# A change to a kernel

A Trainium2 kernel in raw Bass. Each change is traced through the code before it is run; then its result is given, and at the end why.

## The inputs

From the reference program:

~~~python
kernel_name = 'mk_gnn_preln_d4_gnn_r8_8a4b7c'
~~~

The reference program's inputs, by name, type and shape:

~~~text
x: float32 [6250, 48]
src: int32 [200000]
dst: int32 [200000]
edge_attr_40: float32 [200000, 40]
edge_weight: float32 [200000]
node_type_119: int32 [6250]
node_vec: float32 [6250]
L0_gnn_Wq: float32 [4, 48, 48]
L0_gnn_gq: float32 [4, 48]
L0_gnn_bq: float32 [4, 48]
L0_gnn_Wk: float32 [4, 48, 48]
L0_gnn_gk: float32 [4, 48]
L0_gnn_bk: float32 [4, 48]
L0_gnn_Wm: float32 [4, 48, 48]
L0_gnn_Wu: float32 [4, 96, 48]
L0_gnn_go: float32 [4, 48]
L0_gnn_bo: float32 [4, 48]
L0_gnn_F1W: float32 [40, 48]
L0_gnn_F1b: float32 [48]
L0_gnn_F2W: float32 [48, 48]
L0_gnn_F2b: float32 [48]
L0_gnn_gn: float32 [48]
L0_gnn_bn: float32 [48]
L0_gnn_emb: float32 [119, 32]
L0_gnn_adapt: float32 [32, 32]
L1_gnn_w_rel1: float32 [48, 48]
L1_gnn_w_root1: float32 [48, 48]
L1_gnn_b1: float32 [48]
L1_gnn_w_rel2: float32 [48, 48]
L1_gnn_w_root2: float32 [48, 48]
L1_gnn_b2: float32 [48]
L2_gnn_W1: float32 [48, 40]
L2_gnn_b1: float32 [48]
L2_gnn_W2: float32 [48, 48]
L2_gnn_b2: float32 [48]
L2_gnn_emb: float32 [119, 32]
L2_gnn_adaptW: float32 [32, 32]
L2_gnn_gamma: float32 [48]
L2_gnn_beta: float32 [48]
L3_gnn_W: float32 [48, 48]
L3_gnn_b: float32 [48]
~~~

## The kernel

This version passes the check below. Parts that the changes do not touch are left out, as marked.

~~~python
from contextlib import ExitStack
import concourse.bass as bass
from concourse import mybir
F32 = mybir.dt.float32
BF16 = mybir.dt.bfloat16
I32 = mybir.dt.int32
ALU = mybir.AluOpType
ACT = mybir.ActivationFunctionType
AX = mybir.AxisListType
ACT_ENGINE, PE_ENGINE, DVE_ENGINE = (mybir.EngineType.Activation, mybir.EngineType.PE, mybir.EngineType.DVE)
P = 128
N = 6250
E = 200000
H = 48
R = 40
G = 32
L = 4
CUT = 6.0
PI = 3.141592653589793
NB = -(-N // P)
LAST = N - (NB - 1) * P
GT = 2
GS = GT * P
RING = 16
R8 = 8
NG = -(-((E + NB * (GS - 1)) // GS) // RING) * RING
NT = NG * GT
PAD = 255.0
# ... lines 29 to 34 stand in the diff
TG, TA, TC = H + 1 + G, 2 * H + 2, H + 1
BIG = 1.0e30
NB7 = 7
W96 = 2 * H
PS_PAD = 64
LAYER_CHAIN = 32
# ... lines 41 to 47 stand in the diff
    def __call__(self, ins):
        self.n += 1
        ins.then_inc(self.sem, 1)
        self.eng.wait_ge(self.sem, self.base + self.n)
def again(eng, sem, base, g, ring):
# ... lines 53 to 59 stand in the diff
            return {}
        nc, kind, row = blocks
        _, regs = nc.values_load_multi_w_load_instructions(
            row[0:1, bass.ds(first, count)], engines=(kind,), min_val=0, max_val=NB - 1,
            skip_runtime_bounds_check_because="VectorE clamps it")
        return regs
    def turn(k, u, regs, at):
        for lag, f in steps:
            if not isinstance(k, int) or 0 <= k - lag < NG:
                b = () if blocks is None else (regs[u - lag + at],)
                f(k - lag, (u - lag) % RING, *b)
# ... lines 71 to 77 stand in the diff
    if depth:
        regs = load(NG - R8, R8)
        for u in range(depth):
            turn(NG + u, u, regs, R8)
def build(nc, a, out):
    ctx = ExitStack()
    with ctx:
        def sb(name, shape, dt=F32):
            return ctx.enter_context(nc.sbuf_tensor(name, shape, dt))
        def sem(name):
            return ctx.enter_context(nc.semaphore(name))
# ... lines 89 to 100 stand in the diff
        tabs = sb("table_stage", [P, NB * TA])
        acc = sb("acc", [P, NB * TC])
        qt = sb("q_turned", [P, NB * P])
        emb = sb("emb_nodes", [P, NB * G])
        mult = sb("mult", [P, NB])
# ... lines 106 to 111 left out
        idx_d = sb("idx_by_dst", [P, NT + 2 * RING], I32)
        key_s = sb("key_by_src", [P, NT])
        cut_w = sb("cutoff", [P, NT])
        key_d = sb("key_by_dst", [P, NT])
# ... lines 116 to 122 stand in the diff
        nothot = ring[:, 0:4 * P].bitcast(BF16)
        prob = ring[:, 512:512 + 4 * GS]
        probt = ring[:, 1536:1536 + 4 * GS]
        kturn = ring[:, 2560:2560 + 4 * GS]
# ... lines 127 to 131 left out
        hcut = ring[:, 2048:2048 + R8 * GT * H]
        msg = ring[:, 2816:2816 + R8 * GT * TC]
        eat = ring[:, 3600:3600 + 4 * GS]
        ebt = ring[:, 4624:4624 + 4 * GS]
        hid = ring[:, 5648:5648 + 4 * GS]
# ... lines 137 to 149 stand in the diff
        src_i = acc[0:EP, 0:ET].bitcast(I32)
        dst_i = tabs[0:EP, 2 * ET:3 * ET].bitcast(I32)
        row_s = xs[0:EP, 0:ET].bitcast(I32)
        row_d = idx_d[0:EP, 0:ET]
        bf, t1 = z[0:EP, 0:ET], z[0:EP, ET:2 * ET]
# ... lines 155 to 157 left out
        gf, incl, base = sb("gf", [P, NB]), sb("incl", [P, NB]), sb("base", [P, NB])
# ... lines 159 to 170 left out
        lpar = sb("layer_vec", [P, L * 6 * H])
        lcur = sb("layer_cur", [P, 6 * H])
        wqk = sb("wqk", [H, L * W96])
        wqk_c = sb("wqk_c", [H, W96])
# ... lines 175 to 183 stand in the diff
        def blocks(t, w):
            return t[:, 0:NB * w].rearrange("p (b c) -> p b c", c=w)
        def ringv(t, n, w):
            return t.rearrange("p (s t c) -> p s t c", s=n, c=w)
# ... lines 188 to 200 stand in the diff
            "ints_loaded", "params_loaded", "nodes_loaded", "nodes_zeroed"))
        consts_ready, iota_ready, cols_ready = sem("consts_ready"), sem("iota_ready"), sem("cols_ready")
        counts_ready, sums_ready = sem("counts_ready"), sem("sums_ready")
        rows_placed, pairs_placed = sem("rows_placed"), sem("pairs_placed")
        rec_loaded = [sem(f"rec_loaded{u}") for u in range(2)]
        rec_staged = sem("rec_staged")
        scattered = [sem(f"scattered{u}") for u in range(2)]
        pair_staged = [sem(f"pair_staged{u}") for u in range(2)]
        pair_scattered = [sem(f"pair_scattered{u}") for u in range(2)]
        chunk_loaded = [sem(f"chunk_loaded{u}") for u in range(2)]
        chunk_used = sem("chunk_used")
        pairs_loaded = sem("pairs_loaded")
        emb_gathered = sem("emb_gathered")
        emb_used = sem("emb_used")
        wmu_made, wmu_copied, wmu_moved = sem("wmu_made"), sem("wmu_copied"), sem("wmu_moved")
        node_done = sem("node_done")
        ln_var, ln_std = sem("ln_var"), sem("ln_std")
        rec_parts, x_cleared, tabs_free = sem("rec_parts"), sem("x_cleared"), sem("tabs_free")
        angle_ready, cosine_done, degree_ready, degree_root = (sem(s) for s in (
            "angle_ready", "cosine_done", "degree_ready", "degree_root"))
        x_ready = sem("x_ready")
        proj_t, proj_evac, proj_mm, proj_out = (sem(s) for s in ("proj_t", "proj_evac", "proj_mm", "proj_out"))
        turn_t, turn_evac = sem("turn_t"), sem("turn_evac")
        table_ready, table_stored = sem("table_ready"), sem("table_stored")
        idx_staged = sem("idx_staged")
        gathered = [sem(f"gathered{s}") for s in range(RING)]
# ... lines 227 to 233 stand in the diff
        out_stored = sem("out_stored")
        def hold(eng, name, *waits):
            for s, v in waits:
                eng.wait_ge(s, v)
                eng.sem_inc(tick[name], 1)
        block = ctx.enter_context(nc.Block())
        @block.sync
        def _(sp):
# ... lines 242 to 247 stand in the diff
                         ("b1", "L1_gnn_b1"), ("b2", "L1_gnn_b2"), ("b3", "L3_gnn_b")):
                par(vec[n][:, :], a[k].partition_broadcast(P))
            lp = lpar[:, :].rearrange("p (l k c) -> p l k c", l=L, c=H)
            for j, k in enumerate(("gq", "gk", "bq", "bk", "go", "bo")):
# ... lines 252 to 254 left out
            par(wq3[:, :, H:W96], a["L0_gnn_Wk"].rearrange("l k c -> k l c"))
            par(ww[0:H, :].rearrange("p (l c) -> p l c", l=L), a["L0_gnn_Wu"][:, 0:H, :].rearrange("l k c -> k l c"))
            par(wub.rearrange("p (l c) -> p l c", l=L), a["L0_gnn_Wu"][:, H:W96, :].rearrange("l k c -> k l c"))
            par(wm_t.rearrange("p (l c) -> p l c", l=L), a["Wm_t"].rearrange("l k c -> k l c"))
# ... lines 259 to 268 stand in the diff
            par(w3[:, :], a["L3_gnn_W"])
            sp.wait_ge(nodes_zeroed, 2)
            for dst, src in ((mult, a["node_vec"]), (ztype, a["node_type_119"])):
                sp.dma_start(dst[:, 0:NB - 1], src[0:(NB - 1) * P].rearrange("(b p) -> p b", p=P), allow_slow_non_contiguous=True).then_inc(nodes_loaded, 16)
                sp.dma_start(dst[0:LAST, NB - 1:NB], src[(NB - 1) * P:N].rearrange("(p k) -> p k", k=1)).then_inc(nodes_loaded, 16)
            sp.wait_ge(pads_ready, 1)
# ... lines 275 to 281 stand in the diff
            def load_ea(i, u):
                if not (isinstance(i, int) and i == 0):
                    sp.wait_ge(scattered[u], i * (16 * SU))
                sp.dma_start(stage[0:EP, u, :, 0:R], ea[:, bass.ds(i * (2 * SU) + u * SU, SU), :]).then_inc(rec_loaded[u], 16)
            sp.wait_ge(node_done, 1)
            for u in range(2):
                load_ea(0, u)
# ... lines 289 to 300 stand in the diff
            for u in range(2):
                sp.wait_ge(scattered[u], SI * SU * 16)
            for c in range(NT // XT):
# ... lines 304 to 338 stand in the diff
            sp.dma_start(out[(NB - 1) * P:N, :], xs3[0:LAST, NB - 1, :]).then_inc(out_stored, 16)
            sp.wait_ge(out_stored, 32)
        @block.gpsimd
        def _(pool):
            pool.iota(ioi, pattern=[[1, NG]], base=0, channel_multiplier=0).then_inc(iota_ready, 1)
# ... lines 344 to 347 left out
            pool.memset(mult[:, :], 1.0).then_inc(nodes_zeroed, 1)
# ... lines 349 to 356 left out
            def gather_emb(table):
                for b in range(NB):
                    pool.indirect_dma_start(out=emb3[:, b, :], out_offset=None, in_=table,
                                            in_offset=bass.IndirectOffsetOnAxis(ap=ztype[:, b:b + 1], axis=0)).then_inc(emb_gathered, 16)
            pool.wait_ge(nodes_loaded, 64)
            gather_emb(a["L0_gnn_emb"])
            def scatter(i, u):
                hold(pool, "pool", (rec_loaded[u], (i + 1) * 16), (rec_staged, i * 2 + u + 1))
                for j in range(SU):
                    pool.indirect_dma_start(out=rec_rows, out_offset=bass.IndirectOffsetOnAxis(ap=stage_i[0:EP, u, j:j + 1], axis=0),
                                            in_=stage[0:EP, u, j, :], in_offset=None).then_inc(scattered[u], 16)
            pool.wait_ge(pads_stored, 16 * (NT // PS_PAD))
            for u in range(2):
                scatter(0, u)
            with pool.Fori(1, SI) as i:
                for u in range(2):
# ... lines 373 to 388 stand in the diff
                    n = base + 1 if isinstance(g, int) and g < RING else base + g - RING + 2
                    hold(pool, "pool", (idx_staged, n))
# ... lines 391 to 398 stand in the diff
            gather_emb(a["L2_gnn_emb"])
            gather(tab_c, TC, L + 1)
            gather(tab_c, TC, L + 2)
            gather(tab_g, TG, L + 3)
# ... lines 403 to 405 left out
        def got_ea(pass_no, g, s):
            return (pass_no * (NG // R8) + 1) * 16 + (g - s % R8) * (16 // R8)
        @block.scalar
        def _(act):
            def put(i, u):
                if not (isinstance(i, int) and i == 0):
                    hold(act, "act", (scattered[u], i * (16 * SU)))
                cols = bass.ds(i * (2 * SU) + u * SU, SU)
                act.activation(stage_i[0:EP, u, :], row_s[:, cols], ACT.Copy).then_inc(rec_parts, 1)
                act.activation(stage[0:EP, u, :, C_W], w_e[:, cols], ACT.Copy).then_inc(rec_parts, 1)
                act.activation(stage[0:EP, u, :, C_KEY], krel_e[:, cols], ACT.Copy).then_inc(rec_parts, 1)
                act.activation(stage[0:EP, u, :, C_IDX], oth_e[:, cols], ACT.Copy).then_inc(rec_parts, 1)
# ... lines 418 to 435 left out
            def project(k):
                b0 = At.proj * NB7
                with act.Fori(0, NB7) as j:
                    act.wait_ge(proj_t, b0 + j + 1)
                    act.activation(xt_sb[0:k, :], ps[0:k, 0:NB7 * P], ACT.Copy).then_inc(proj_evac, 1)
                At.proj = At.proj + 1
            def turned(k):
                b0 = At.turn * NB7
                with act.Fori(0, NB7) as j:
                    hold(act, "act", (turn_t, b0 + j + 1))
                    act.activation(qt[0:k, bass.ds(j * (NB7 * P), NB7 * P)], ps[0:k, 0:NB7 * P], ACT.Copy).then_inc(turn_evac, 1)
# ... lines 447 to 449 left out
            act.activation(cut_w[:, :], cut_w[:, :], ACT.Sin, bias=half_pi[:, 0:1], scale=-PI / CUT).then_inc(cosine_done, 1)
            act.activation(logm[:, :], logm[:, :], ACT.Ln).then_inc(cosine_done, 1)
            def gated(c):
                base = c * NG
# ... lines 454 to 460 stand in the diff
                def silu(g, s):
# ... lines 462 to 470 stand in the diff
                    act.activation(qcur[0:H + 1, r * P:(r + 1) * P], qt[0:H + 1, bass.ds(b * P, P)], ACT.Copy).then_inc(att["q"], 1)
                    act.wait_ge(att["kt"], base + g + 1)
                    act.activation(kturn[0:H + 1, r * GS:(r + 1) * GS], ps_t[0:H + 1, par, 0:GS], ACT.Copy).then_inc(att["kt_evac"], 1)
                def exps(g, s, _):
                    r, par = s % 4, s % 2
                    act.wait_ge(att["rdif"], base + g + 1)
                    act.activation(decay[:, s % R8:s % R8 + 1], rdif[:, s % R8:s % R8 + 1], ACT.Exp).then_inc(att["decay"], 1)
                    act.activation(prob[:, r * GS:(r + 1) * GS], ps_s[:, par, 0:GS], ACT.Exp,
                                   bias=nmn[:, s % R8:s % R8 + 1]).then_inc(att["probs"], 1)
                def back(g, s, _):
                    r, par = s % 4, s % 2
                    act.wait_ge(att["pt"], base + g + 1)
                    again(act, att["agg"], base, g, 4)
                    act.activation(probt[:, r * GS:(r + 1) * GS], ps_p[:, par, 0:GS], ACT.Copy).then_inc(att["pt_evac"], 1)
# ... lines 485 to 513 left out
        def _(pe):
            pe.wait_ge(consts_ready, 7)
            pe.wait_ge(params_loaded, PARAMS * 16)
            for l in range(L):
                last = pe.matmul(ps_s[0:H, 0, l * H:(l + 1) * H], wm_t[:, l * H:(l + 1) * H], wub[:, l * H:(l + 1) * H],
# ... lines 519 to 526 left out
            def turn_blocks(src, j):
                for i in range(NB7):
                    last = pe.transpose(ps[0:W96, i * P:(i + 1) * P], src[:, (j * NB7 + i) * W96:(j * NB7 + i + 1) * W96], ident[:, :])
                return last
            def project(src, k, w, n):
                hold(pe, "pe", (x_ready, At.x + 1))
                b0 = At.proj * NB7
                for j in range(NB7):
                    turn_blocks(src, j).then_inc(proj_t, 1)
                    pe.wait_ge(proj_evac, b0 + j + 1)
                    for i in range(NB7):
                        last = pe.matmul(ps[:, 4 * 512 + i * P:4 * 512 + i * P + n], xt_sb[0:k, i * P:(i + 1) * P], w,
                                         start=True, stop=True)
                    last.then_inc(proj_mm, 1)
                    hold(pe, "pe", (proj_out, b0 + j + 1))
                At.proj, At.x = At.proj + 1, At.x + 1
            def turned(src):
                hold(pe, "pe", (x_ready, At.x + 1))
                b0 = At.turn * NB7
                for j in range(NB7):
                    turn_blocks(src, j).then_inc(turn_t, 1)
                    hold(pe, "pe", (turn_evac, b0 + j + 1))
                At.turn, At.x = At.turn + 1, At.x + 1
            def gated(c, pass_no):
                base = c * NG
# ... lines 552 to 572 stand in the diff
                    for t in range(GT):
                        last = pe.matmul(ps_p[:, par, t * P:(t + 1) * P], ebt[0:G, r * GS + t * P:r * GS + (t + 1) * P],
                                         qt[0:G, bass.ds(b * P, P)], start=True, stop=True)
                    last.then_inc(gate["bil"], 1)
                def second(g, s, _):
# ... lines 578 to 586 stand in the diff
                    pe.wait_ge(gate["msg"], base + g + 1)
                    pe.wait_ge(gate["mj"], base + g + 1)
                    again(pe, gate["acc"], base, g, 2)
# ... lines 590 to 596 stand in the diff
                    par = s % 2
                    pe.wait_ge(att["keys"], base + g + 1)
                    again(pe, att["kt_evac"], base, g, 2)
                    pe.sem_inc(tick["pe"], 1)
                    for t in range(GT):
                        last = pe.transpose(ps_t[0:H + 1, par, t * P:(t + 1) * P], rows4[:, s, t, 0:H + 1], ident[:, :])
                    last.then_inc(att["kt"], 1)
                def scores(g, s):
                    r, par = s % 4, s % 2
                    pe.wait_ge(att["q"], base + g + 1)
                    pe.wait_ge(att["kt_evac"], base + g + 1)
                    pe.wait_ge(att["mask"], base + g + 1)
                    again(pe, att["probs"], base, g, 2)
                    for t in range(GT):
                        pe.matmul(ps_s[:, par, t * P:(t + 1) * P], qcur[0:H + 1, r * P:(r + 1) * P],
                                  kturn[0:H + 1, r * GS + t * P:r * GS + (t + 1) * P], start=True, stop=False)
                        last = pe.matmul(ps_s[:, par, t * P:(t + 1) * P], nothot4[:, r, t, :], neg_i[:, :],
                                         start=False, stop=True)
                    last.then_inc(att["scores"], 1)
                def back(g, s):
# ... lines 617 to 619 left out
                    for t in range(GT):
                        last = pe.transpose(ps_p[:, par, t * P:(t + 1) * P], prob[:, r * GS + t * P:r * GS + (t + 1) * P], ident[:, :])
                    last.then_inc(att["pt"], 1)
                def total(g, s):
# ... lines 624 to 626 left out
                    for t in range(GT):
                        last = pe.matmul(ps_a[:, par, 0:TC], probt[:, r * GS + t * P:r * GS + (t + 1) * P],
# ... lines 629 to 631 left out
            def summed(c, pass_no):
                base = c * NG
                def total(g, s):
# ... lines 635 to 638 left out
                    for t in range(GT):
                        last = pe.matmul(ps_a[:, par, 0:TC], hot4[:, s % R8, t, :], rows4[:, s, t, 0:TC], start=t == 0, stop=t == GT - 1)
# ... lines 641 to 659 left out
            gated(1, L + 3)
            summed(2, L + 4)
            project(z, H, w3[:, :], H)
        @block.vector
# ... lines 664 to 669 stand in the diff
            do(dve.memset(pads, 0.0))
            dve.memset(padv[:, :, C_KEY], PAD).then_inc(pads_ready, 1)
            dve.wait_ge(iota_ready, 1)
            do(dve.tensor_copy(ioc[:, :], ioi[:, 0:P]))
            do(dve.tensor_copy(iog, ioi[0:1, :]))
            def slots(key_i, rel, row, blk, n):
                do(dve.tensor_scalar(t1.bitcast(I32), key_i, 7, None, ALU.logical_shift_right))
                do(dve.tensor_copy(bf, t1.bitcast(I32)))
                do(dve.tensor_scalar(t1.bitcast(I32), key_i, P - 1, None, ALU.bitwise_and))
                do(dve.tensor_copy(rel, t1.bitcast(I32)))
                for c in range(NB):
                    do(dve.tensor_scalar(t1, bf, float(c), None, ALU.is_equal, ALU.add, accum_out=cnt[0:EP, c:c + 1]))
                dve.sem_inc(counts_ready, 1)
                dve.wait_ge(sums_ready, n + 1)
                do(dve.tensor_scalar(gi[:, :], ps_p[:, 0, 0:NB], float(GS - 1), None, ALU.add))
                do(dve.tensor_scalar(gi[:, :], gi[:, :], 8, None, ALU.logical_shift_right))
                do(dve.tensor_copy(gf[:, :], gi[:, :]))
                do(dve.tensor_tensor_scan(incl[:, :], gf[:, :], zero49[:, :], 0.0, ALU.add, ALU.add))
                do(dve.tensor_tensor(base[:, :], incl[:, :], gf[:, :], ALU.subtract))
                do(dve.tensor_scalar(base[:, :], base[:, :], float(GS), -1.0, ALU.mult, ALU.add))
                do(dve.tensor_tensor(base[0:EP, :], base[0:EP, :], ps_p[0:EP, 1, 0:NB], ALU.add))
                do(dve.memset(pos, 0.0))
                do(dve.memset(blf, 0.0))
                do.base = do.base + do.n
                do.n = 0
                b0 = do.base
                with dve.Fori(0, NB) as c:
                    do.base, do.n = c * 5 + b0, 0
                    col = bass.ds(c, 1)
                    do(dve.tensor_scalar(t1, bf, iocf[0:EP, col], None, ALU.is_equal))
                    do(dve.tensor_tensor_scan(t2, t1, zero_e, base[0:EP, col], ALU.add, ALU.add))
                    do(dve.tensor_tensor(t1, t1, t2, ALU.mult))
                    do(dve.tensor_tensor(pos, pos, t1, ALU.add))
                    do(dve.scalar_tensor_tensor(blf, iog, incl[0:1, col], blf, ALU.is_ge, ALU.add))
                do.base, do.n = b0 + NB * 5, 0
                do(dve.tensor_scalar(blk[:, :], blf, float(NB - 1), None, ALU.min))
                do(dve.tensor_copy(t1.bitcast(I32), pos))
                do(dve.tensor_scalar(t2.bitcast(I32), t1.bitcast(I32), P - 1, None, ALU.bitwise_and))
                do(dve.tensor_scalar(pos.bitcast(I32), t1.bitcast(I32), 7, None, ALU.logical_shift_right))
                do(dve.scalar_tensor_tensor(row, t2.bitcast(I32), float(NT), pos.bitcast(I32), ALU.mult, ALU.add))
            iocf = ioc
            zero49 = z1
            do(dve.memset(zero49[:, :], 0.0))
            do(dve.memset(zero_e, 0.0))
            dve.wait_ge(ints_loaded, 48)
            do(dve.tensor_copy(oth_e, dst_i))
# ... lines 716 to 726 stand in the diff
                v = (z, yq)[c % 2][:, 0:XT * RW].rearrange("p (t c) -> p t c", c=RW)
                o = slice(c * XT, (c + 1) * XT)
                do(dve.tensor_copy(idx_s[:, o], v[:, :, C_IDX]))
                do(dve.tensor_copy(key_s[:, o], v[:, :, C_KEY]))
                do(dve.tensor_copy(cut_w[:, o], v[:, :, C_W]))
                dve.sem_inc(chunk_used, 1)
# ... lines 733 to 739 left out
            dve.sem_inc(x_cleared, 1)
            dve.wait_ge(nodes_loaded, 64)
            do(dve.tensor_scalar(logm[:, :], mult[:, :], 1.0, None, ALU.max))
            dve.sem_inc(angle_ready, 1)
            do(dve.memset(z[:, :], 0.0))
            do(dve.memset(yq[:, :], 0.0))
# ... lines 746 to 752 stand in the diff
                return v.unsqueeze(2).to_broadcast([P, w, H])
            def wide(v, w=H):
                return v.unsqueeze(1).to_broadcast([P, NB, w])
            def norm(src, dst, w=NB, relu=False):
# ... lines 757 to 762 left out
                dve.sem_inc(ln_var, 1)
# ... lines 764 to 781 left out
            def add_up(sums, base, idx, scale):
                def step(g, s, b):
                    o = acc[:, bass.ds(b * TC, TC)]
                    dve.wait_ge(sums["agg"], base + g + 1)
                    again(dve, sums["acc"], base, g, 1)
                    if scale is None:
                        dve.tensor_tensor(o, o, ps_a[:, s % 2, 0:TC], ALU.add).then_inc(sums["acc"], 1)
                    else:
                        dve.wait_ge(sums["decay"], base + g + 1)
                        dve.scalar_tensor_tensor(o, o, scale[:, s % R8:s % R8 + 1], ps_a[:, s % 2, 0:TC], ALU.mult, ALU.add).then_inc(sums["acc"], 1)
                    dve.tensor_copy(ids[:, s * GT:(s + 1) * GT], idx[:, bass.ds(g * GT + RING * GT, GT)]).then_inc(idx_staged, 1)
# ... lines 793 to 796 left out
            def gated(c, pass_no):
                base = c * NG
                def front(g, s, _):
                    one_hot(key_s, g, s, hot4[:, s % R8], ALU.is_equal).then_inc(gate["hot"], 1)
                    dve.wait_ge(gathered[s], got(pass_no, g, s))
                    dve.tensor_tensor(hcut4[:, s % R8], rows4[:, s, :, 0:H],
                                      cut_w[:, bass.ds(g * GT, GT)].unsqueeze(2).to_broadcast([P, GT, H]), ALU.mult).then_inc(gate["hcut"], 1)
                def logits(g, s, _):
                    dve.wait_ge(gate["bil"], base + g + 1)
                    dve.wait_ge(gate["hot"], base + g + 1)
                    for t in range(GT):
                        last = dve.tensor_tensor_reduce(out=junk[:, (s % 4) * GS + t * P:(s % 4) * GS + (t + 1) * P], in0=hot4[:, s % R8, t, :], in1=ps_p[:, s % 2, t * P:(t + 1) * P],
                                                        scale=1.0, scalar=0.0, op0=ALU.mult, op1=ALU.add,
# ... lines 810 to 820 stand in the diff
                dve.wait_ge(gate["acc"], base + NG)
            def attention(base, pass_no):
                def front(g, s, _):
                    r = s % 4
                    one_hot(key_s, g, s, nothot4[:, r], ALU.not_equal).then_inc(att["mask"], 1)
                    dve.wait_ge(gathered[s], got(pass_no, g, s))
                    dve.wait_ge(ea_loaded[s % R8], got_ea(pass_no, g, s))
                    dve.scalar_tensor_tensor(rows4[:, s, :, 0:R], ear4[:, s % R8, :, 0:R], 0.1, rows4[:, s, :, 0:R],
                                             ALU.mult, ALU.add).then_inc(att["keys"], 1)
                def peak(g, s, b):
                    dve.wait_ge(att["scores"], base + g + 1)
                    dve.tensor_reduce(gmax[:, s % R8:s % R8 + 1], ps_s[:, s % 2, 0:GS], AX.X, ALU.max, negate=True).then_inc(att["gmax"], 1)
                    dve.wait_ge(att["gmax"], base + g + 1)
                    again(dve, att["saved"], base, g, 1)
                    dve.tensor_tensor(nmn[:, s % R8:s % R8 + 1], gmax[:, s % R8:s % R8 + 1], nmax[:, bass.ds(b, 1)], ALU.min).then_inc(att["nmn"], 1)
                    dve.wait_ge(att["nmn"], base + g + 1)
                    dve.tensor_tensor(rdif[:, s % R8:s % R8 + 1], nmn[:, s % R8:s % R8 + 1], nmax[:, bass.ds(b, 1)], ALU.subtract).then_inc(att["rdif"], 1)
                    dve.wait_ge(att["rdif"], base + g + 1)
# ... lines 839 to 886 left out
            with dve.Fori(0, L) as l:
# ... lines 888 to 911 left out
                dve.sem_inc(x_ready, 1)
# ... lines 913 to 918 left out
                dve.sem_inc(tick["dve"], 1)
                assert do.n == LAYER_CHAIN, do.n
            do.base, do.n = b0 + L * LAYER_CHAIN, 0
            At.proj, At.ln = L * LAYER_PROJ + p0, L * LAYER_LN + n0
            do(dve.tensor_tensor(xs3, xs3, z3[:, :, 0:H], ALU.add))
# ... lines 924 to 931 stand in the diff
            do(dve.tensor_scalar(deg[:, :], acc3[:, :, H], 1.0, None, ALU.add))
            do(dve.tensor_copy(z3[:, :, H:W96], acc3[:, :, 0:H]))
            dve.sem_inc(x_ready, 1)
            projected(H)
            do(dve.tensor_tensor(yq3[:, :, 0:H], yq3[:, :, 0:H], wide(vec["b1"][:, :]), ALU.add))
# ... lines 937 to 940 left out
            dve.sem_inc(x_ready, 1)
            projected(H)
            do(dve.tensor_tensor(yq3[:, :, 0:H], yq3[:, :, 0:H], wide(vec["b2"][:, :]), ALU.add))
# ... lines 944 to 985 left out
~~~

## The check

Each version is built for the chip and then run in the instruction-level simulator with its race detector on. The run must end, and the outputs must be finite and agree with the reference within bounds. A version can fail by a data race, a semaphore race, a deadlock, NaN or inf, wrong values, a read of memory that it has not written, or a refusal by the build. The simulator fills memory that was never written with NaN and refuses most reads of bytes that still belong to an earlier tile.

## Change 1, to the kernel above

~~~diff
--- before.py
+++ after.py
@@ -29,6 +29,10 @@
 EP, ET = 125, E // 125
 SU = 8
 SI = ET // (2 * SU)
+SU2 = 16
+SI2 = ET // (2 * SU2)
+SI2_EARLY = 8
+PACK = 256
 RW = 44
 C_W, C_KEY, C_IDX = R, R + 1, R + 2
 XT = 104
@@ -41,7 +45,7 @@
 PARAMS = 7 + 6 + 2 + 3 + 2 * 7 + 1
 LAST_X = 2 + 3 * L + 1 + 1 + 2 + 1 + 1
 LAYER_PROJ, LAYER_TURN, LAYER_LN, LAYER_X = 2, 1, 2, 3
-assert NB == NB7 * NB7 and ET * EP == E and SI * 2 * SU == ET and NT % XT == 0 and NT % PS_PAD == 0
+assert NB == NB7 * NB7 and ET * EP == E and SI * 2 * SU == ET and SI2 * 2 * SU2 == ET and N * PACK < 1 << 24 and NT % XT == 0 and NT % PS_PAD == 0
 class Chain:
     def __init__(self, eng, sem):
         self.eng, self.sem, self.base, self.n = eng, sem, 0, 0
@@ -53,7 +57,7 @@
     if isinstance(g, int) and g < ring:
         return
     eng.wait_ge(sem, base + g + 1 - ring)
-def walk(eng, steps, blocks=None):
+def walk(eng, steps, blocks=None, also=None):
     depth = max(lag for lag, _ in steps)
     def load(first, count):
         if blocks is None:
@@ -71,7 +75,16 @@
     regs = load(0, RING)
     for u in range(RING):
         turn(u, u, regs, 0)
-    with eng.Fori(1, NG // RING) as i:
+        if also:
+            also(0, u)
+    first = 1
+    if also:
+        first = SI2 - SI2_EARLY
+        with eng.Fori(1, first) as i:
+            for u in range(RING):
+                turn(i * RING + u, u, {}, 0)
+                also(i, u)
+    with eng.Fori(first, NG // RING) as i:
         regs = load(i * RING - R8, RING + R8)
         for u in range(RING):
             turn(i * RING + u, u, regs, R8)
@@ -89,12 +102,13 @@
         def dram(name, shape, dt=F32):
             return nc.dram_tensor(name, shape, dt, kind="Internal").ap()
         rec = dram("slot_records", [P, NT * RW])
-        rec2 = dram("slot_pairs", [P, NT * 2])
+        rec2 = dram("slot_pairs", [P, NT])
+        gate1 = dram("gates_second", [P, NT * H])
         tab_g = dram("tab_gated", [NB * P, TG])
         tab_a = dram("tab_attention", [NB * P, TA])
         tab_c = dram("tab_conv", [NB * P, TC])
         rec_rows = rec.rearrange("p (t c) -> (p t) c", c=RW)
-        rec2_rows = rec2.rearrange("p (t c) -> (p t) c", c=2)
+        rec2_rows = rec2.rearrange("p (t c) -> (p t) c", c=1)
         xs = sb("x_sum", [P, NB * H])
         z = sb("z", [P, NB * W96])
         yq = sb("yq", [P, NB * W96])
@@ -116,7 +130,8 @@
         blk_s = sb("block_by_src", [1, NG], I32)
         blk_d = sb("block_by_dst", [1, NG], I32)
         rows = sb("gathered", [P, RING * GT * TA])
-        ear = sb("edge_records", [P, R8 * GT * RW])
+        ear = sb("edge_records", [P, R8 * GT * H])
+        kept = sb("gates_kept", [P, 4 * GT * H])
         ids = sb("idx_stage", [P, RING * GT], I32)
         ring = sb("ring", [P, 7200])
         hot = ring[:, 0:R8 * GS]
@@ -137,13 +152,13 @@
         logit = ring[:, 6672:6672 + R8 * GT]
         junk = ring[:, 6688:6688 + 2 * GS].bitcast(BF16)
         xt_sb = ring[:, 4624:4624 + NB7 * P]
-        pads = qt[:, ET:ET + 2 * NT]
-        pair_l = tabs[:, 0:2 * NT].rearrange("p (t c) -> p t c", c=2)
+        pads = qt[:, ET:ET + PS_PAD * RW]
+        pair_l = tabs[:, 0:NT]
         stage = ring[:, 3200:3200 + 2 * SU * RW].rearrange("p (u j c) -> p u j c", u=2, c=RW)
         stage_i = ring[:, 3904:3904 + 2 * SU].bitcast(I32).rearrange("p (u j) -> p u j", u=2)
-        pair_e = ring[0:EP, 0:2 * ET].rearrange("p (t c) -> p t c", c=2)
-        stage2 = ring[:, 3920:3920 + 4 * SU].rearrange("p (u j) -> p u j", u=2)
-        stage2_i = ring[:, 3952:3952 + 2 * SU].bitcast(I32).rearrange("p (u j) -> p u j", u=2)
+        pair_e = key_d[0:EP, 0:ET]
+        stage2 = sb("pair_stage", [P, 2, SU2])
+        stage2_i = sb("pair_row_stage", [P, 2, SU2], I32)
         w_e = qt[0:EP, 0:ET]
         krel_e = tabs[0:EP, 0:ET]
         oth_e = tabs[0:EP, ET:2 * ET]
@@ -175,9 +190,9 @@
         ww = sb("ww", [W96, L * H])
         ww_c = sb("ww_c", [W96, H])
         wm_t, wub, wmu = (ring[0:H, 4900 + k * L * H:4900 + (k + 1) * L * H] for k in range(3))
-        f1 = [sb(f"f1_{k}", [R, H]) for k in range(2)]
-        fb1 = [sb(f"fb1_{k}", [H, 1]) for k in range(2)]
-        f2 = [sb(f"f2_{k}", [H + 1, H]) for k in range(2)]
+        f1 = sb("f1", [R, W96])
+        fb1 = sb("fb1", [W96, 1])
+        f2 = sb("f2", [W96 + 1, W96])
         adp = [sb(f"adp_{k}", [G, G]) for k in range(2)]
         wc = [sb(f"wc_{k}", [W96, H]) for k in range(2)]
         w3 = sb("w3", [H, H])
@@ -188,13 +203,16 @@
         xs3, z3, yq3 = blocks(xs, H), blocks(z, W96), blocks(yq, W96)
         acc3, emb3 = blocks(acc, TC), blocks(emb, G)
         rows4 = ringv(rows[:, :], RING, TA)
-        ear4 = ringv(ear[:, :], R8, RW)
+        ear4 = ringv(ear[:, 0:R8 * GT * RW], R8, RW)
+        gear4 = ringv(ear[:, :], R8, H)
+        kept4 = kept[:, :].rearrange("p (s c) -> p s c", s=4)
         hot4, nothot4 = ringv(hot, R8, P), ringv(nothot, 4, P)
         hcut4, msg4 = ringv(hcut, R8, H), ringv(msg, R8, TC)
         ps = ctx.enter_context(nc.psum_tensor("ps", [P, 8 * 512], F32))
         psv = ps[:, :].rearrange("p (k n) -> p k n", n=512)
         ps_t, ps_s, ps_p, ps_a = (psv[:, 2 * k:2 * k + 2, :] for k in range(4))
         tick = {e: sem(f"tick_{e}") for e in ("pool", "act", "pe", "dve")}
+        f2_cleared = sem("f2_cleared")
         pads_ready, pads_stored, pairs_ready, pairs_stored = (sem(s) for s in (
             "pads_ready", "pads_stored", "pairs_ready", "pairs_stored"))
         ints_loaded, params_loaded, nodes_loaded, nodes_zeroed = (sem(s) for s in (
@@ -227,7 +245,8 @@
         ea_loaded = [sem(f"ea_loaded{s}") for s in range(R8)]
         conv = {n: sem("conv_" + n) for n in ("hot", "agg", "acc")}
         gate = {n: sem("gate_" + n) for n in (
-            "hot", "hcut", "t", "evac", "evac_e", "mj", "hid", "bil", "act", "logit", "out", "msg", "agg", "acc")}
+            "hot", "hcut", "t", "evac", "evac_e", "mj", "hid", "bil", "act", "logit", "out", "msg", "agg", "acc", "kept")}
+        gates_stored = [sem(f"gates_stored{s}") for s in range(4)]
         att = {n: sem("att_" + n) for n in (
             "keys", "mask", "kt", "kt_evac", "q", "scores", "gmax", "nmn", "rdif", "saved",
             "decay", "probs", "pt", "pt_evac", "agg", "acc")}
@@ -242,6 +261,7 @@
             sp.dma_start(src_i, a["src"].rearrange("(p t) -> p t", p=EP)).then_inc(ints_loaded, 16)
             sp.dma_start(dst_i, a["dst"].rearrange("(p t) -> p t", p=EP)).then_inc(ints_loaded, 16)
             sp.dma_start(w_e, a["edge_weight"].rearrange("(p t) -> p t", p=EP)).then_inc(ints_loaded, 16)
+            sp.wait_ge(f2_cleared, 1)
             def par(dst, src):
                 sp.dma_start(dst, src).then_inc(params_loaded, 16)
             for n, k in (("gn", "L0_gnn_gn"), ("bn", "L0_gnn_bn"), ("gamma", "L2_gnn_gamma"), ("beta", "L2_gnn_beta"),
@@ -259,10 +279,11 @@
             for k, (w1, b1, w2, b2, ad) in enumerate((
                     ("L0_gnn_F1W", "L0_gnn_F1b", "L0_gnn_F2W", "L0_gnn_F2b", "adapt_t"),
                     ("W1_t", "L2_gnn_b1", "W2_t", "L2_gnn_b2", "L2_gnn_adaptW"))):
-                par(f1[k][:, :], a[w1])
-                par(fb1[k][:, :], a[b1].rearrange("(c k) -> c k", k=1))
-                par(f2[k][0:H, :], a[w2])
-                par(f2[k][H:H + 1, :], a[b2].rearrange("(k c) -> k c", k=1))
+                o = slice(k * H, (k + 1) * H)
+                par(f1[:, o], a[w1])
+                par(fb1[o, :], a[b1].rearrange("(c k) -> c k", k=1))
+                par(f2[o, o], a[w2])
+                par(f2[W96:W96 + 1, o], a[b2].rearrange("(k c) -> k c", k=1))
                 par(adp[k][:, :], a[ad])
                 par(wc[k][0:H, :], a[f"L1_gnn_w_root{k + 1}"])
                 par(wc[k][H:W96, :], a[f"L1_gnn_w_rel{k + 1}"])
@@ -275,7 +296,7 @@
             for c in range(NT // PS_PAD):
                 sp.dma_start(rec[:, c * PS_PAD * RW:(c + 1) * PS_PAD * RW], pads[:, 0:PS_PAD * RW]).then_inc(pads_stored, 16)
             sp.wait_ge(pairs_ready, 1)
-            sp.dma_start(rec2, pads).then_inc(pairs_stored, 16)
+            sp.dma_start(rec2, pads[:, 0:NT]).then_inc(pairs_stored, 16)
             sp.wait_ge(wmu_copied, 1)
             sp.dma_start(ww[H:W96, :], wmu).then_inc(wmu_moved, 16)
             ea = a["edge_attr_40"].rearrange("(p t) c -> p t c", p=EP)
@@ -289,12 +310,12 @@
             with sp.Fori(1, SI) as i:
                 for u in range(2):
                     load_ea(i, u)
-            pair_cols = ring[0:EP, 0:2 * ET]
             def load_pairs(i, u):
                 if not (isinstance(i, int) and i == 0):
-                    sp.wait_ge(pair_scattered[u], i * (16 * SU))
-                sp.dma_start(stage2_i[0:EP, u, :], row_d[:, bass.ds(i * (2 * SU) + u * SU, SU)]).then_inc(pair_staged[u], 16)
-                sp.dma_start(stage2[0:EP, u, :], pair_cols[:, bass.ds((i * (2 * SU) + u * SU) * 2, 2 * SU)]).then_inc(pair_staged[u], 16)
+                    sp.wait_ge(pair_scattered[u], i * (16 * SU2))
+                cols = bass.ds(i * (2 * SU2) + u * SU2, SU2)
+                sp.dma_start(stage2_i[0:EP, u, :], row_d[:, cols]).then_inc(pair_staged[u], 16)
+                sp.dma_start(stage2[0:EP, u, :], pair_e[:, cols]).then_inc(pair_staged[u], 16)
             sp.wait_ge(pairs_placed, 1)
             for u in range(2):
                 load_pairs(0, u)
@@ -304,35 +325,50 @@
                 if c >= 2:
                     sp.wait_ge(chunk_used, c - 1)
                 sp.dma_start((z, yq)[c % 2][:, 0:XT * RW], rec[:, c * XT * RW:(c + 1) * XT * RW]).then_inc(chunk_loaded[c % 2], 16)
-            with sp.Fori(1, SI) as i:
+            with sp.Fori(1, SI2_EARLY) as i:
                 for u in range(2):
                     load_pairs(i, u)
-            for u in range(2):
-                sp.wait_ge(pair_scattered[u], SI * SU * 16)
             sp.wait_ge(x_cleared, 1)
             sp.dma_start(xs3[:, 0:NB - 1, :], a["x"][0:(NB - 1) * P, :].rearrange("(b p) c -> p b c", p=P)).then_inc(nodes_loaded, 16)
             sp.dma_start(xs3[0:LAST, NB - 1, :], a["x"][(NB - 1) * P:N, :]).then_inc(nodes_loaded, 16)
             def store_table(tab, w, n):
                 sp.wait_ge(table_ready, n)
                 sp.dma_start(tab.rearrange("(b p) c -> p b c", p=P), blocks(tabs, w)).then_inc(table_stored, 16)
-            def load_edges(base, pass_no, used):
+            def load_edges(base, used, store=(), also=None):
                 def step(g, s):
                     s = s % R8
                     again(sp, used, base, g, R8)
                     sp.dma_start(ear[:, s * GT * RW:(s + 1) * GT * RW],
                                  rec[:, bass.ds(g * (GT * RW), GT * RW)]).then_inc(ea_loaded[s], 16)
+                walk(sp, [(0, step), *store], also=also)
+            def load_later_pairs(i, k):
+                if k % R8 == 0:
+                    load_pairs(i + SI2_EARLY, k // R8)
+            def store_gates(g, s):
+                sp.wait_ge(gate["kept"], g + 1)
+                sp.dma_start(gate1[:, bass.ds(g * (GT * H), GT * H)], kept4[:, s % 4, :]).then_inc(gates_stored[s % 4], 16)
+            def load_gates():
+                def step(g, s):
+                    s = s % R8
+                    again(sp, gate["msg"], NG, g, R8)
+                    sp.dma_start(ear[:, s * GT * H:(s + 1) * GT * H],
+                                 gate1[:, bass.ds(g * (GT * H), GT * H)]).then_inc(ea_loaded[s], 16)
                 walk(sp, [(0, step)])
             store_table(tab_g, TG, 1)
-            load_edges(0, 0, gate["t"])
+            load_edges(0, gate["t"], [(12, store_gates)], load_later_pairs)
             with sp.Fori(0, L) as l:
                 store_table(tab_a, TA, l + 2)
-                load_edges(l * NG, l + 1, att["keys"])
+                load_edges(l * NG, att["keys"])
             sp.wait_ge(tabs_free, 1)
-            sp.dma_start(tabs[:, 0:2 * NT], rec2).then_inc(pairs_loaded, 16)
+            for u in range(2):
+                sp.wait_ge(pair_scattered[u], SI2 * SU2 * 16)
+            sp.dma_start(pair_l, rec2).then_inc(pairs_loaded, 16)
             store_table(tab_c, TC, L + 2)
             store_table(tab_c, TC, L + 3)
             store_table(tab_g, TG, L + 4)
-            load_edges(NG, L + 1, gate["t"])
+            for k in range(4):
+                sp.wait_ge(gates_stored[k], NG // 4 * 16)
+            load_gates()
             store_table(tab_c, TC, L + 5)
             sp.wait_ge(x_ready, LAST_X)
             sp.dma_start(out[0:(NB - 1) * P, :].rearrange("(b p) c -> p b c", p=P), xs3[:, 0:NB - 1, :]).then_inc(out_stored, 16)
@@ -373,16 +409,24 @@
                     scatter(i, u)
             def scatter2(i, u):
                 hold(pool, "pool", (pair_staged[u], (i + 1) * 32))
-                for j in range(SU):
-                    pool.indirect_dma_start(out=rec2_rows, out_offset=bass.IndirectOffsetOnAxis(ap=stage2_i[0:EP, u, j:j + 1], axis=0),
-                                            in_=stage2[0:EP, u, 2 * j:2 * j + 2], in_offset=None).then_inc(pair_scattered[u], 16)
+                for j in range(SU2):
+                    scatter_pair(u, j)
+            def scatter_pair(u, j):
+                pool.indirect_dma_start(out=rec2_rows, out_offset=bass.IndirectOffsetOnAxis(ap=stage2_i[0:EP, u, j:j + 1], axis=0),
+                                        in_=stage2[0:EP, u, j:j + 1], in_offset=None).then_inc(pair_scattered[u], 16)
+            def scatter_later(i, k):
+                u, j = k // R8, k % R8
+                if j == 0:
+                    hold(pool, "pool", (pair_staged[u], (i + SI2_EARLY + 1) * 32))
+                for n in range(2 * SU2 // RING):
+                    scatter_pair(u, j * (2 * SU2 // RING) + n)
             pool.wait_ge(pairs_stored, 16)
             for u in range(2):
                 scatter2(0, u)
-            with pool.Fori(1, SI) as i:
+            with pool.Fori(1, SI2_EARLY) as i:
                 for u in range(2):
                     scatter2(i, u)
-            def gather(tab, w, pass_no):
+            def gather(tab, w, pass_no, also=None):
                 hold(pool, "pool", (table_stored, (pass_no + 1) * 16))
                 base = pass_no * (NG + 1)
                 def step(g, s):
@@ -391,8 +435,8 @@
                     for t in range(GT):
                         pool.indirect_dma_start(out=rows4[:, s, t, 0:w], out_offset=None, in_=tab,
                                                 in_offset=bass.IndirectOffsetOnAxis(ap=ids[:, s * GT + t:s * GT + t + 1], axis=0)).then_inc(gathered[s], 16)
-                walk(pool, [(0, step)])
-            gather(tab_g, TG, 0)
+                walk(pool, [(0, step)], also=also)
+            gather(tab_g, TG, 0, scatter_later)
             with pool.Fori(0, L) as l:
                 gather(tab_a, TA, l + 1)
             pool.wait_ge(emb_used, 1)
@@ -454,7 +498,8 @@
                 def evac(g, s):
                     r, par = s % 4, s % 2
                     act.wait_ge(gate["t"], base + g + 1)
-                    act.activation(eat[0:R, r * GS:(r + 1) * GS], ps_t[0:R, par, 0:GS], ACT.Copy).then_inc(gate["evac"], 1)
+                    if c == 0:
+                        act.activation(eat[0:R, r * GS:(r + 1) * GS], ps_t[0:R, par, 0:GS], ACT.Copy).then_inc(gate["evac"], 1)
                     act.activation(ebt[0:G, r * GS:(r + 1) * GS], ps_t[0:G, par, GS:2 * GS], ACT.Copy).then_inc(gate["evac_e"], 1)
                     again(act, gate["agg"], base, g, R8)
                     act.activation(msg4[:, s % R8, :, H], rows4[:, s, :, H], ACT.Copy).then_inc(gate["mj"], 1)
@@ -462,9 +507,9 @@
                     r, par = s % 4, s % 2
                     act.wait_ge(gate["hid"], base + g + 1)
                     again(act, gate["out"], base, g, 4)
-                    act.activation(hid[0:H, r * GS:(r + 1) * GS], ps_s[0:H, par, 0:GS], ACT.Silu,
-                                   bias=fb1[c][:, 0:1]).then_inc(gate["act"], 1)
-                walk(act, [(2, silu), (0, evac)])
+                    act.activation(hid[0:W96, r * GS:(r + 1) * GS], ps_s[0:W96, par, 0:GS], ACT.Silu,
+                                   bias=fb1[:, 0:1]).then_inc(gate["act"], 1)
+                walk(act, [(2, silu), (0, evac)] if c == 0 else [(0, evac)])
             def attention(base):
                 def evac(g, s, b):
                     r, par = s % 4, s % 2
@@ -552,21 +597,23 @@
                 def turn(g, s, _):
                     par = s % 2
                     pe.wait_ge(gathered[s], got(pass_no, g, s))
-                    pe.wait_ge(ea_loaded[s % R8], got_ea((0, L + 1)[c], g, s))
+                    if c == 0:
+                        pe.wait_ge(ea_loaded[s % R8], got_ea(0, g, s))
                     again(pe, gate["evac_e"], base, g, 2)
                     pe.sem_inc(tick["pe"], 1)
-                    for t in range(GT):
+                    for t in range(GT if c == 0 else 0):
                         pe.transpose(ps_t[0:R, par, t * P:(t + 1) * P], ear4[:, s % R8, t, 0:R], ident[:, :])
                     for t in range(GT):
                         last = pe.transpose(ps_t[0:G, par, GS + t * P:GS + (t + 1) * P], rows4[:, s, t, H + 1:TG], ident[:, :])
                     last.then_inc(gate["t"], 1)
                 def first(g, s, b):
                     r, par = s % 4, s % 2
-                    pe.wait_ge(gate["evac"], base + g + 1)
-                    again(pe, gate["act"], base, g, 2)
-                    pe.sem_inc(tick["pe"], 1)
-                    pe.matmul(ps_s[0:H, par, 0:GS], f1[c][:, :], eat[0:R, r * GS:(r + 1) * GS],
-                              start=True, stop=True).then_inc(gate["hid"], 1)
+                    if c == 0:
+                        pe.wait_ge(gate["evac"], base + g + 1)
+                        again(pe, gate["act"], base, g, 2)
+                        pe.sem_inc(tick["pe"], 1)
+                        pe.matmul(ps_s[0:W96, par, 0:GS], f1[:, :], eat[0:R, r * GS:(r + 1) * GS],
+                                  start=True, stop=True).then_inc(gate["hid"], 1)
                     hold(pe, "pe", (gate["evac_e"], base + g + 1))
                     if not (isinstance(g, int) and g < 2):
                         hold(pe, "pe", (gate["logit"], base + g - 1))
@@ -578,9 +625,10 @@
                     r, par = s % 4, s % 2
                     pe.wait_ge(gate["act"], base + g + 1)
                     again(pe, gate["msg"], base, g, 2)
-                    for t in range(GT):
-                        last = pe.matmul(ps_a[:, par, P + t * H:P + (t + 1) * H], hid[0:H + 1, r * GS + t * P:r * GS + (t + 1) * P],
-                                         f2[c][:, :], start=True, stop=True)
+                    again(pe, gate["kept"], base, g, 2)
+                    for t in range(GT):
+                        last = pe.matmul(ps_a[:, par, P + t * W96:P + (t + 1) * W96], hid[0:W96 + 1, r * GS + t * P:r * GS + (t + 1) * P],
+                                         f2[:, :], start=True, stop=True)
                     last.then_inc(gate["out"], 1)
                 def total(g, s, _):
                     par = s % 2
@@ -590,7 +638,7 @@
                     for t in range(GT):
                         last = pe.matmul(ps_a[:, par, 0:TC], hot4[:, s % R8, t, :], msg4[:, s % R8, t, :], start=t == 0, stop=t == GT - 1)
                     last.then_inc(gate["agg"], 1)
-                walk(pe, [(5, total), (3, second), (0, turn), (1, first)],
+                walk(pe, [(5, total), (3, second), (0, turn), (1, first)] if c == 0 else [(5, total), (0, turn), (1, first)],
                      (nc, PE_ENGINE, blk_s))
             def attention(base, pass_no):
                 def turn(g, s):
@@ -664,6 +712,7 @@
         def _(dve):
             do = Chain(dve, node_done)
             do(dve.memset(ring[:, 3200:3200 + 2 * SU * RW], 0.0))
+            dve.memset(f2[:, :], 0.0).then_inc(f2_cleared, 1)
             dve.memset(eps[:, :], 1e-5).then_inc(cols_ready, 1)
             dve.memset(half_pi[:, :], PI / 2).then_inc(cols_ready, 1)
             padv = pads[:, 0:PS_PAD * RW].rearrange("p (t c) -> p t c", c=RW)
@@ -716,11 +765,11 @@
             slots(src_i, krel_e, row_s, blk_s, 0)
             dve.sem_inc(rows_placed, 1)
             dve.wait_ge(pads_stored, 16 * (NT // PS_PAD))
-            do(dve.memset(pads, 0.0))
-            do(dve.memset(pads.rearrange("p (t c) -> p t c", c=2)[:, :, 1], PAD))
+            do(dve.memset(pads[:, 0:NT], PAD))
             dve.sem_inc(pairs_ready, 1)
-            do(dve.tensor_copy(pair_e[:, :, 0], src_i))
-            slots(dst_i, pair_e[:, :, 1], row_d, blk_d, 1)
+            slots(dst_i, pair_e, row_d, blk_d, 1)
+            do(dve.tensor_copy(t1, src_i))
+            do(dve.scalar_tensor_tensor(pair_e, t1, float(PACK), pair_e, ALU.mult, ALU.add))
             dve.sem_inc(pairs_placed, 1)
             for c in range(NT // XT):
                 dve.wait_ge(chunk_loaded[c % 2], 16 * (c // 2 + 1))
@@ -746,7 +795,7 @@
             dve.wait_ge(cosine_done, 2)
             do(dve.scalar_tensor_tensor(cut_w[:, :], cut_w[:, :], 1.0, keep, ALU.add, ALU.mult))
             do(dve.memset(qt[:, :], 1.0))
-            do(dve.memset(hid[0:H + 1, :], 1.0))
+            do(dve.memset(hid[0:W96 + 1, :], 1.0))
             class At:
                 ln = proj = turn = 0
             def bc(v, w=NB):
@@ -810,11 +859,20 @@
                                                         accum_out=logit[:, s % R8 * GT + t:s % R8 * GT + t + 1])
                     last.then_inc(gate["logit"], 1)
                 def message(g, s, _):
-                    dve.wait_ge(gate["out"], base + g + 1)
+                    if c == 0:
+                        dve.wait_ge(gate["out"], base + g + 1)
+                        if not (isinstance(g, int) and g < 4):
+                            dve.wait_ge(gates_stored[s % 4], (g - s % 4) * (16 // 4))
+                        both = ps_a[:, s % 2, P:P + GT * W96].rearrange("p (t c) -> p t c", c=W96)
+                        dve.tensor_copy(kept4[:, s % 4, :].rearrange("p (t c) -> p t c", c=H), both[:, :, H:W96]).then_inc(gate["kept"], 1)
+                        gates = [both[:, t, 0:H] for t in range(GT)]
+                    else:
+                        dve.wait_ge(ea_loaded[s % R8], got_ea(L + 1, g, s))
+                        gates = [gear4[:, s % R8, t, :] for t in range(GT)]
                     dve.wait_ge(gate["hcut"], base + g + 1)
                     dve.wait_ge(gate["logit"], base + g + 1)
                     for t in range(GT):
-                        last = dve.scalar_tensor_tensor(msg4[:, s % R8, t, 0:H], ps_a[:, s % 2, P + t * H:P + (t + 1) * H],
+                        last = dve.scalar_tensor_tensor(msg4[:, s % R8, t, 0:H], gates[t],
                                                         logit[:, s % R8 * GT + t:s % R8 * GT + t + 1], hcut4[:, s % R8, t, :], ALU.add, ALU.mult)
                     last.then_inc(gate["msg"], 1)
                 walk(dve, [(0, front), (2, logits), (4, message), (6, add_up(gate, base, idx_s, None))], (nc, DVE_ENGINE, blk_s))
@@ -924,8 +982,11 @@
             norm(xs3, z3[:, :, 0:H], relu=True)
             dve.sem_inc(tabs_free, 1)
             dve.wait_ge(pairs_loaded, 16)
-            do(dve.tensor_copy(idx_d[:, 0:NT], pair_l[:, :, 0]))
-            do(dve.tensor_copy(key_d[:, :], pair_l[:, :, 1]))
+            pair_i = tabs[:, NT:2 * NT].bitcast(I32)
+            do(dve.tensor_copy(pair_i, pair_l))
+            do(dve.tensor_scalar(pair_l.bitcast(I32), pair_i, PACK - 1, None, ALU.bitwise_and))
+            do(dve.tensor_copy(key_d[:, :], pair_l.bitcast(I32)))
+            do(dve.tensor_scalar(idx_d[:, 0:NT], pair_i, 8, None, ALU.logical_shift_right))
             do(dve.memset(idx_d[:, NT:NT + 2 * RING], 0))
             conv_table()
             summed(0)
~~~

### Trace

1. Diff in order.
 - Constants SU2=16, SI2=50, SI2_EARLY=8, PACK=256. `walk` gains `also` and a second loop.
 - `rec2` is one column wide; `gate1` is a new DRAM tensor.
 - `ear` grows to 768 columns; `kept` is new.
 - `pads` and `pair_l` shrink; `pair_e` (now in `key_d`), `stage2` and `stage2_i` move.
 - `f1`, `fb1`, `f2` are fused to 96 wide. New semaphores: `f2_cleared`, `kept`, four `gates_stored`.
 - SP: waits on `f2_cleared`, splits the pair loads, stores and later loads gates. Pool: splits the pair scatters.
 - ACT and PE: the filter MLP runs only for c==0, on 96 rows. DVE: packs pairs, copies gates to `kept`, unpacks pairs.

2. Sizes. NB=49 and ET=1600. (200000+49*255)//256=830, which rounds up to NG=832, so NT=1664. `pads` is `qt[:, 1600:4416]` of 6272 columns, and `pads[:, 0:NT]` lies inside. `pair_e = key_d[0:EP, 0:ET]` uses 1600 of 1664 columns. `pair_i` ends at 3328 of 4802. SBUF growth is 1536 (kept) + 256 (ear) + 256 (stages) bytes per partition; other allocations are left out, so no total can be formed.

3. Packing. Does `src_i` survive `slots(dst_i, ...)`? `src_i` lies in `acc`. The former code read it after `slots(src_i...)`, and the second call uses the same scratch apart from `pair_e`, `row_d` and `blk_d`, none of them in `acc`. `t1` is free once `row` is written. The value is src*256+key, at most about 1.6 million, below 2^24, so fp32 is exact. A pad is 255.0, which decodes to index 0 and key 255, as before. The unpack writes `pair_l.bitcast(I32)` only after `pair_i` is taken, each through `do`, which waits.

4. Pair pipeline counts. Early loads are i=0..7. `first`=42, so `also` runs i=0 unrolled and 1..41 in the loop, giving 8..49: 50 rounds. The following loop runs 42..51, for 52 in all. Pool at k: u=k//8, j=k%8, pairs 2j and 2j+1, hence 16 per u. SP waits `pair_scattered[u]` at (i+8)*256; no further increment can exist, because Pool first needs `pair_staged[u]` at (i+9)*32. Both counts are exact, and only one round per u is in flight. The final wait is 50*16*16=12800.

5. Can SP and Pool lock? SP at turn 16i waits on scatters Pool issued at gathers 16(i-1)..16(i-1)+7. At 16i+8 it waits on those up to gather 16i-1. Pool at gather 16i waits for SP's turn 16i, which needs `gate["t"]` ≥ 16i-7 and `kept` ≥ 16i-11. Those need gathers no later than about 16i-8, already issued. There is no cycle.

6. Lifetimes of late pair data. `key_d` and `idx_d` are overwritten after `pairs_loaded`, and SP issues that load after `pair_scattered` reaches 12800, so the staging reads are over. `stage2` now has its own storage, so the `ring` views written in the gated pass no longer meet it. The buffer named `keep` is defined in lines left out, so whether it shares `key_d` cannot be read.

7. The removed `pair_scattered` wait before the x load: what did it protect? `ring` and the stages, now separate. `row_s` in `xs` is read by ACT before the scatters, which SP awaits through `scattered`. `pads` in `qt` is read by the `rec2` store. Pool awaits `pairs_stored`, and SP hears of it through `pair_scattered` in its early loop. Whether DVE's `memset(qt)` sees that store done rests on unchanged lines; that memset follows waits that precede the removed one's effect.

8. Gate store ring. `message(g)` for g≥4 waits `gates_stored[g%4]` at (g-g%4)*4: at g=4, 16; at g=7, 16; at g=831, 3312. Slot stores before g number (g-g%4)/4, each adding 16, so this is exact. SP stores g-4 at turn g+8, whose load waits `t` ≥ g+1. PE's turn of g follows `second(g-3)` and `total(g-5)`, needing messages only up to g-5. The gather of g needs an index staged by `add_up(g-16)`. DVE stuck in `message(g)` therefore does not block it. The drain loop covers g=820..831. The final waits are 208*16=3328.

9. PSUM bank of `ps_a`. Columns 128..319 fit in 512. Does `total(g)` collide with the `kept` copy? `total` waits `gate["msg"]`, incremented by a later instruction on the same engine. The Trainium skill's PSUM page says VectorE queues are strict FIFO, so the copy is ahead of it. `second(g+2)` waits both `msg` and `kept`. `second(g)` beside `add_up(g-2)`: DVE runs `message(g)`, which waits `out`, first. `total(g)` then waits `acc` through ring 2. In c==1, `message` reads no PSUM and `total` keeps `msg`, `mj` and `acc`.

10. Fused weights. `f2` [97,96] is zeroed, then SP waits `f2_cleared` before filling the diagonal blocks and row 96, so every element is written. DVE issues that memset without waiting on SP. Parameters stay seven per k. `hid[0:97]` is set to 1.0, silu writes rows 0..95, and row 96 is the bias. The output for c=1 is columns 48..95, which is `both[:, :, H:W96]`. The 97-row contraction and 96 output partitions start at partition 0 and are legal.

11. Second pass. `load_gates` rewrites `ear` at 96 columns per slot, overlapping the old 88-column slots. Are attention reads over? SP has passed `table_ready` L+2..L+4, which follow them on DVE. Reuse waits `msg` ≥ NG+g-7. `got_ea(L+1, ...)` counts 5*104 loads before, matching pass 0 plus four attention passes. PE and ACT skip `evac`, `hid`, `act` and `out` together. `ebt` reuse is held by PE order: `t(g)` follows `first(g-4)`. `ps_p` keeps its `logit` hold.

12. No fault shows on the printed lines. The riskiest new access is the `kept` ring under a lagging store, closed by `dve.wait_ge(gates_stored[s % 4], (g - s % 4) * (16 // 4))`, with deadlock excluded in step 8. What remains open is unseen aliases of `key_d`, whether `memset(qt)` sees the `rec2` store done, and the SBUF total. The forecast is that the check is met.

Verdict before the run: it passes the check (chance of passing: 80 in 100).

### Result

The version passed the check.

## Why change 1 passed

A near version deadlocked:

~~~text
DeadlockException: Deadlock detected!
simulate(): machine quiescent with 9 timeline(s) still parked — deadlock:
  The program has branches, so an instruction said to be still to come may never run.
  Core 0: DVE is stuck at I-10957 (TensorCopy, kernel.py:869): gates_stored0 (Sem200) is 0 and must be >= 16. Nothing found on this core adds to it.
  Core 0: PL is stuck at I-1828 (EventSemaphore, just before kernel.py:438): idx_staged (Sem157) is 3 and must be >= 4. DVE I-10971 (TensorCopy, kernel.py:843) would add 1, but comes 7 instructions after I-10957, where DVE is stuck; 194 more instructions would add to it.
[cut]
~~~

From that version to this one:

~~~diff
--- before.py
+++ after.py
@@ -335,5 +335,5 @@
                 sp.wait_ge(table_ready, n)
                 sp.dma_start(tab.rearrange("(b p) c -> p b c", p=P), blocks(tabs, w)).then_inc(table_stored, 16)
-            def load_edges(base, used, also=None):
+            def load_edges(base, used, store=(), also=None):
                 def step(g, s):
                     s = s % R8
@@ -341,13 +341,11 @@
                     sp.dma_start(ear[:, s * GT * RW:(s + 1) * GT * RW],
                                  rec[:, bass.ds(g * (GT * RW), GT * RW)]).then_inc(ea_loaded[s], 16)
-                walk(sp, [(0, step)], also=also)
+                walk(sp, [(0, step), *store], also=also)
             def load_later_pairs(i, k):
                 if k % R8 == 0:
                     load_pairs(i + SI2_EARLY, k // R8)
-            def store_gates():
-                def step(g, s):
-                    sp.wait_ge(gate["kept"], g + 1)
-                    sp.dma_start(gate1[:, bass.ds(g * (GT * H), GT * H)], kept4[:, s % 4, :]).then_inc(gates_stored[s % 4], 16)
-                return step
+            def store_gates(g, s):
+                sp.wait_ge(gate["kept"], g + 1)
+                sp.dma_start(gate1[:, bass.ds(g * (GT * H), GT * H)], kept4[:, s % 4, :]).then_inc(gates_stored[s % 4], 16)
             def load_gates():
                 def step(g, s):
@@ -358,5 +356,5 @@
                 walk(sp, [(0, step)])
             store_table(tab_g, TG, 1)
-            load_edges(0, gate["t"], load_later_pairs)
+            load_edges(0, gate["t"], [(12, store_gates)], load_later_pairs)
             with sp.Fori(0, L) as l:
                 store_table(tab_a, TA, l + 2)
~~~

The riskiest addition is the four-slot `kept` ring. From group 4 on, DVE's `message` waits `gates_stored[s % 4]` at `(g - s % 4) * (16 // 4)`, and only SP's `store_gates` adds to those semaphores. SP must therefore issue the stores during the same pass, while it is still loading edges. `walk(sp, [(0, step), *store], also=also)`, called with `[(12, store_gates)]`, does that.

The near version shows what this prevents. There `load_edges` walked `[(0, step)]` only, and in the printed hunks `store_gates()` merely returned its step. In `message(4)` DVE waits for (4 - 0) * 4 = 16, and the message reads `gates_stored0 (Sem200) is 0 and must be >= 16. Nothing found on this core adds to it.` Pool's stop follows from it: `idx_staged` is 3 and needs 4, and the next increment comes behind the stuck `TensorCopy` on DVE.

The lag of 12 also closes no cycle. The store of group g-4 comes at SP turn g+8, after a load that waits `gate["t"]` ≥ g+1. PE's turn of g needs messages only up to g-5, so it does not need the blocked `message(g)`. Other lags: not run. The rule, that a wait needs an increment its engines can reach, comes from the code and the message.

The trace in hindsight. The forecast was right. Step 8 decided it: it puts the stores in the walk at lag 12, counts 16 at g=4 and 3312 at g=831, and excludes the SP/DVE/PE cycle; these recount correctly.

Step 4 is false in "giving 8..49: 50 rounds". Rounds 8..49 number 42; with the early rounds 0..7 the total is 50, and the final wait of 12800 stands.

Step 7 left `memset(qt)` open, step 6 on `keep` rested on left-out lines, and step 2 formed no space total. The pass settles these for the build and the race detector; for the timing on the chip it settles nothing.

To carry over. When a change adds a staging ring whose writer waits for a store's semaphore, check that the storing engine really issues that store inside the loop it is then running, and that the store's lag needs no work behind the blocked writer.
